# A change to a kernel

A Trainium2 kernel in Tile for eight cores. Each change is traced through the code before it is run; then its result is given, and at the end why.

## The inputs

From the reference program:

~~~python
kernel_name = 'mk_sandwich_d1_jaxref_r8_2fe901'
~~~

The reference program's inputs, by name, type and shape, before any split over the cores:

~~~text
L0_attn_x: bfloat16 [1, 2048, 128]
L0_attn_Wq: bfloat16 [128, 128]
L0_attn_Wk: bfloat16 [128, 128]
L0_attn_Wv: bfloat16 [128, 128]
L0_attn_gq: bfloat16 [8]
L0_attn_gk: bfloat16 [8]
L0_attn_Wo: bfloat16 [128, 128]
L0_attn_bo: bfloat16 [128]
L0_attn_ln_w: bfloat16 [128]
L0_attn_ln_b: bfloat16 [128]
L0_ffn_ln_gamma: bfloat16 [128]
L0_ffn_ln_beta: bfloat16 [128]
L0_ffn_router_w: bfloat16 [128, 8]
L0_ffn_gate_up_w: bfloat16 [8, 128, 1024]
L0_ffn_down_w: bfloat16 [8, 512, 128]
L0_ffn_shared_gate_up_w: bfloat16 [128, 256]
L0_ffn_shared_down_w: bfloat16 [128, 128]
~~~

## The kernel

This version passes the check below.

~~~python
import math
import numpy as np
import concourse.bass as bass
import concourse.tile as tile
from concourse import mybir
F32 = mybir.dt.float32
BF16 = mybir.dt.bfloat16
F16 = mybir.dt.float16
ACT = mybir.ActivationFunctionType
ALU = mybir.AluOpType
AX = mybir.AxisListType
NCORES = 8
D = 128
H = 16
HD = 8
TOK = 256
NT = TOK // 128
THRESH = 0.29514
SHARP = 15.0
EPS = 1e-5
E = 8
F = 512
FC = F // 128
SIG10 = 1.0 / (1.0 + math.exp(-10.0))
SIGM10 = 1.0 / (1.0 + math.exp(10.0))
ALL = [list(range(NCORES))]
GROUPS = [(0, 0, 64), (0, 64, 64), (1, 0, 64), (1, 64, 32), (1, 96, 32)]
SLOTS = 4
def input_shard_spec():
    return {"L0_attn_x": (None, ("core_a", "core_b", "hbm"), None)}
def kernel(tc, ins, outs):
    nc = tc.nc
    out = outs[0]
    pid = nc.vector.partition_id()
    NG = len(GROUPS)
    eye = np.eye(128, dtype=np.float16)
    hm = np.zeros((128, H, 32), np.float16)
    for p in range(128):
        hm[p, p // HD, :] = 1.0
    rep = np.zeros((128, 128), np.float16)
    for p in range(128):
        rep[p % HD, p] = 1.0
    iot = np.tile(np.arange(E, dtype=np.float16), (128, 1))
    eye_d = nc.inline_tensor(eye, name="eye_table")
    c16_d = nc.inline_tensor(np.concatenate([rep, hm.reshape(128, -1), iot], axis=1), name="c16_table")
    with (
        tc.sbuf_pool(name="const", bufs=1) as cst,
        tc.sbuf_pool(name="work", bufs=2) as wk,
        tc.sbuf_pool(name="sig", bufs=4) as sgp,
        tc.psum_pool(name="ps_s", bufs=3) as ps_s,
        tc.psum_pool(name="ps_m", bufs=1) as ps_m,
        tc.sbuf_pool(name="gath", bufs=1) as gp,
        tc.manual_schedule(engines={mybir.EngineType.PE, mybir.EngineType.Activation, mybir.EngineType.DVE, mybir.EngineType.Pool}),
    ):
        x_sb = cst.tile([128, NT, D], BF16, name="x_sb")
        nc.sync.dma_start(out=x_sb[:], in_=ins["L0_attn_x"][0].rearrange("(n p) d -> p n d", p=128))
        ident = cst.tile([128, 128], F16, name="ident")
        nc.scalar.dma_start(out=ident[:], in_=eye_d[:])
        wall = cst.tile([128, 3, D], BF16, name="wall")
        nc.sync.dma_start(out=wall[:, 1, :], in_=ins["L0_attn_Wk"][:, :])
        nc.scalar.dma_start(out=wall[:, 0, :], in_=ins["L0_attn_Wq"][:, :])
        lnwb = cst.tile([128, 2], BF16, name="lnwb")
        nc.sync.dma_start(out=lnwb[:, 0:1], in_=ins["L0_attn_ln_w"][:].rearrange("(p o) -> p o", o=1))
        nc.sync.dma_start(out=lnwb[:, 1:2], in_=ins["L0_attn_ln_b"][:].rearrange("(p o) -> p o", o=1))
        consts = cst.tile([128, 128 + H * 32 + E], F16, name="consts")
        nc.sync.dma_start(out=consts[:], in_=c16_d[:])
        nc.sync.dma_start(out=wall[:, 2, :], in_=ins["L0_attn_Wv"][:, :])
        rep_t = consts[0:HD, 0:128]
        hmask = consts[:, 128 : 128 + H * 32].rearrange("p (h q) -> p h q", h=H)
        iota = consts[:, 128 + H * 32 :]
        g8 = cst.tile([HD, 2], BF16, name="g8")
        nc.gpsimd.dma_start(out=g8[:, 0:1], in_=ins["L0_attn_gq"][:].rearrange("(p o) -> p o", o=1))
        nc.gpsimd.dma_start(out=g8[:, 1:2], in_=ins["L0_attn_gk"][:].rearrange("(p o) -> p o", o=1))
        mhalf = cst.tile([128, 1], F32, name="mhalf")
        nc.gpsimd.memset(mhalf[:], -0.5)
        ones = cst.tile([128, 128], F16, name="ones")
        nc.gpsimd.memset(ones[:], 1.0)
        mine = gp.tile([128, 2 * TOK], F16, name="mine")
        every = gp.tile([128, NCORES, 2 * TOK], F16, name="every")
        fin = gp.tile([128, NT, D], BF16, name="fin")
        evs = [gp.tile([m, NCORES, D], BF16, name=f"ev{g}") for g, (n, p0, m) in enumerate(GROUPS)]
        ccm = tc.collective(replica_groups=ALL, shared_outs=[every[:]] + [e[:] for e in evs], sems=1 + NG)
        cc = ccm.__enter__()
        warm = wk.tile([128, 1], F32, name="warm")
        nc.scalar.activation(out=warm[:], in_=ones[:, 0:1], func=ACT.Sqrt)
        st = wk.tile([128, NT, 6], F32, name="st")
        mv = cst.tile([128, NT, 2], F32, name="mv")
        xch = wk.tile([128, NT, D], F16, name="xch")
        for n in range(NT):
            nc.vector.bn_stats(out=st[:, n, :], in_=x_sb[:, n, :])
        for n in range(NT):
            nc.vector.bn_aggr(out=mv[:, n, :], in_=st[:, n, :])
        for n in range(NT):
            nc.vector.tensor_scalar(out=xch[:, n, :], in0=x_sb[:, n, :], scalar1=mv[:, n, 0:1], scalar2=None, op0=ALU.subtract)
        va = wk.tile([128, 2, NT], F32, name="va")
        nc.vector.tensor_scalar(out=va[:, 1, :], in0=mv[:, :, 1], scalar1=1.0 + EPS, scalar2=EPS * EPS, op0=ALU.mult, op1=ALU.add)
        nc.vector.tensor_scalar(out=va[:, 0, :], in0=mv[:, :, 1], scalar1=EPS, scalar2=None, op0=ALU.add)
        sd = wk.tile([128, 2, NT], F32, name="sd")
        nc.scalar.activation(out=sd[:], in_=va[:], func=ACT.Sqrt)
        xT_ps = ps_s.tile([128, NT, 128], F16, name="xT_ps", tag="s")
        xT = wk.tile([128, NT, 128], F16, name="xT")
        xTs = wk.tile([128, NT, 128], F16, name="xTs")
        for n in range(NT):
            nc.tensor.transpose(xT_ps[:, n, :], xch[:, n, :], ident[:])
        for n in range(NT):
            nc.vector.tensor_scalar(out=xTs[:, n, :], in0=xT_ps[:, n, :], scalar1=lnwb[:, 0:1], scalar2=None, op0=ALU.mult)
            if n == 0:
                sdh = wk.tile([128, NT], F16, name="sdh")
                nc.vector.tensor_copy(out=sdh[:], in_=sd[:, 1, :])
        sdT_ps = ps_m.tile([1, NT, 128], F16, name="sdT_ps", tag="m")
        for n in range(NT):
            nc.tensor.transpose(sdT_ps[:, n, :], sdh[:, n : n + 1], ident[:])
        sdT = wk.tile([1, NT, 128], F16, name="sdT")
        nc.vector.tensor_copy(out=sdT[:], in_=sdT_ps[:])
        bq_ps = ps_m.tile([1, 2 * D], F32, name="bq_ps", tag="acc")
        qk_ps = ps_s.tile([128, NT, 512], F32, name="qk_ps", tag="s")
        nc.tensor.matmul(qk_ps[:, 0, 0 : 2 * D], lhsT=xTs[:, 0, :], rhs=wall[:, 0:2, :], start=True, stop=False)
        nc.tensor.matmul(bq_ps[:], lhsT=lnwb[:, 1:2], rhs=wall[:, 0:2, :], start=True, stop=True)
        nc.tensor.matmul(qk_ps[:, 1, 0 : 2 * D], lhsT=xTs[:, 1, :], rhs=wall[:, 0:2, :], start=True, stop=False)
        bq = wk.tile([1, 2 * D], F16, name="bq")
        nc.scalar.copy(out=bq[:], in_=bq_ps[:])
        for n in range(NT):
            nc.tensor.matmul(qk_ps[:, n, 0 : 2 * D], lhsT=sdT[:, n, :], rhs=bq[:], start=False, stop=True)
        rs = cst.tile([128, 2, NT], F32, name="rs")
        nc.vector.reciprocal(out=rs[:], in_=sd[:])
        lim12 = wk.tile([128, NT], F32, name="lim12")
        nc.vector.tensor_scalar(out=lim12[:], in0=rs[:, 1, :], scalar1=1e12, scalar2=None, op0=ALU.mult)
        qT = cst.tile([128, TOK], F16, name="qT")
        sq = wk.tile([128, NT, 2 * H, HD], F32, name="sq")
        ss = wk.tile([128, NT, 2 * H], F32, name="ss")
        nrm = wk.tile([128, NT, 2 * H], F32, name="nrm")
        rn = wk.tile([128, NT, 2 * H], F32, name="rn")
        qkh = wk.tile([128, NT, 2 * H, HD], F16, name="qkh")
        dummy = wk.tile([128, 1], F32, name="dummy")
        qmg = [cst.tile([128, H, m], F16, name=f"qm{g}") for g, (n, p0, m) in enumerate(GROUPS)]
        def make_qm(g, h0, h1):
            n, p0, m = GROUPS[g]
            a = m // 32
            nc.vector.tensor_tensor(
                out=qmg[g][:, h0:h1, :].rearrange("p h (a q) -> p h a q", q=32),
                in0=qT[:, n * 128 + p0 : n * 128 + p0 + m].rearrange("p (o a q) -> p o a q", o=1, q=32).to_broadcast([128, h1 - h0, a, 32]),
                in1=hmask[:, h0:h1, :].unsqueeze(2).to_broadcast([128, h1 - h0, a, 32]),
                op=ALU.mult,
            )
        gk_ps = ps_s.tile([128, NT, D], F32, name="gk_ps", tag="s")
        v_sb = wk.tile([128, NT, D], F32, name="v_sb")
        bd = cst.tile([128, 2, H, HD], F16, name="bd")
        def l2_scale(n):
            nc.vector.scalar_tensor_tensor(
                out=qkh[:, n],
                in0=rn[:, n, :].unsqueeze(2).to_broadcast([128, 2 * H, HD]),
                scalar=lim12[:, n : n + 1],
                in1=qk_ps[:, n, 0 : 2 * D].rearrange("p (h d) -> p h d", d=HD),
                op0=ALU.min,
                op1=ALU.mult,
            )
        def l2_transpose(n):
            qkT_ps = ps_m.tile([128, 2, 128], F16, name="qkT_ps", tag="m")
            for t in (0, 1):
                nc.tensor.transpose(qkT_ps[:, t, :], qkh[:, n, t * H : (t + 1) * H, :].rearrange("p h d -> p (h d)"), ident[:])
            return qkT_ps
        def l2_copy(n, qkT_ps):
            nc.vector.tensor_copy(out=qT[:, n * 128 : (n + 1) * 128], in_=qkT_ps[:, 0, :])
            nc.vector.tensor_copy(out=mine[:, n * 128 : (n + 1) * 128], in_=qkT_ps[:, 1, :])
        for n in range(NT):
            nc.scalar.activation(out=sq[:, n].rearrange("p a b -> p (a b)"), in_=qk_ps[:, n, 0 : 2 * D], func=ACT.Square)
            nc.vector.tensor_reduce(out=ss[:, n, :], in_=sq[:, n], axis=AX.X, op=ALU.add)
        for n in range(NT):
            nc.scalar.activation(out=nrm[:, n, :], in_=ss[:, n, :], func=ACT.Sqrt)
        nc.scalar.activation(out=dummy[:], in_=nrm[:, NT - 1, 0:1], func=ACT.Sigmoid)
        nc.scalar.copy(out=xT[:], in_=xT_ps[:])
        nc.vector.reciprocal(out=rn[:, 0, :], in_=nrm[:, 0, :])
        l2_scale(0)
        gcol_ps = ps_m.tile([128, 2], F32, name="gcol_ps", tag="acc")
        nc.tensor.matmul(gcol_ps[:], lhsT=rep_t, rhs=g8[:], start=True, stop=True)
        gcol = cst.tile([128, 2], F32, name="gcol")
        t0_ps = l2_transpose(0)
        nc.vector.reciprocal(out=rn[:, 1, :], in_=nrm[:, 1, :])
        l2_copy(0, t0_ps)
        make_qm(0, 0, 8)
        make_qm(0, 8, 16)
        l2_scale(1)
        nc.vector.tensor_copy(out=gcol[:], in_=gcol_ps[:])
        for t in (1, 0):
            nc.vector.tensor_scalar(out=bd[:, t], in0=hmask[:, :, 0:HD], scalar1=gcol[:, t : t + 1], scalar2=None, op0=ALU.mult)
        flags = {"started": False}
        accs = {}
        kv = [mine] + [None] * (NCORES - 1)
        def unit_list(g, js):
            m = GROUPS[g][2]
            kts = [(j, n) for j in js for n in range(NT)]
            cols = [(j, n, c) for j, n in kts for c in range(0, H * m, 512)]
            return [(g, cols[i : i + 2]) for i in range(0, len(cols), 2)]
        def emit_s(u):
            g, cols = u
            ps = ps_s.tile([128, 2, 512], F32, name="s_ps", tag="s")
            q = qmg[g][:].rearrange("p h q -> p (h q)")
            for k, (j, n, c) in enumerate(cols):
                nc.tensor.matmul(ps[:, k, :], lhsT=kv[j][:, n * 128 : (n + 1) * 128], rhs=q[:, c : c + 512], start=True, stop=True)
            sg = sgp.tile([128, 2, 512], F16, name="sg")
            nc.scalar.activation(out=sg[:], in_=ps[:], func=ACT.Sigmoid, bias=-SHARP * THRESH, scale=SHARP)
            return sg
        def emit_av(u, sg):
            g, cols = u
            m = GROUPS[g][2]
            w = HD * (128 // m)
            acc = accs["acc"]
            for k, (j, n, c) in enumerate(cols):
                for b in range(4):
                    i = c // 128 + b
                    nc.tensor.matmul(
                        acc[:, g % SLOTS, i * w : (i + 1) * w],
                        lhsT=sg[:, k, b * 128 : (b + 1) * 128],
                        rhs=kv[j][:, TOK + n * 128 + i * w : TOK + n * 128 + (i + 1) * w],
                        start=not flags["started"],
                        stop=True,
                        skip_group_check=True,
                    )
                    flags["started"] = True
        EARLY = 2
        sched = []
        for g in range(EARLY):
            sched += [(u, False) for u in unit_list(g, [0])]
        NEARLY = len(sched)
        for g in range(NG):
            us = unit_list(g, range(0 if g >= EARLY else 1, NCORES))
            sched += [(u, i == len(us) - 1) for i, u in enumerate(us)]
        pend = []
        def push_s(i):
            u, last = sched[i]
            pend.append((u, emit_s(u), last))
        for n in range(NT):
            nc.tensor.matmul(qk_ps[:, n, 2 * D : 3 * D], lhsT=xT[:, n, :], rhs=wall[:, 2, :], start=True, stop=True)
        t1_ps = l2_transpose(1)
        push_s(0)
        l2_copy(1, t1_ps)
        for n in range(NT):
            nc.vector.tensor_scalar(out=v_sb[:, n, :], in0=qk_ps[:, n, 2 * D : 3 * D], scalar1=rs[:, 0, n : n + 1], scalar2=None, op0=ALU.mult)
        for n in range(NT):
            nc.tensor.matmul(gk_ps[:, n, :], lhsT=mine[:, n * 128 : (n + 1) * 128], rhs=bd[:, 1].rearrange("p h d -> p (h d)"), start=True, stop=True)
        nc.vector.tensor_tensor(out=mine[:, TOK:], in0=gk_ps[:].rearrange("p n d -> p (n d)"), in1=v_sb[:].rearrange("p n d -> p (n d)"), op=ALU.mult)
        inc = cc.remote_dma_broadcast_einops(every[:], mine[:], remote_sem=cc.sems[0], repeat="R p f -> S p R f")
        cc.wait_inc(cc.sems[0], inc, acquire=[every[:]])
        accs["acc"] = ps_m.tile([128, SLOTS, D], F32, name="acc", tag="acc")
        make_qm(1, 0, H)
        for i in range(1, NEARLY):
            push_s(i)
            if len(pend) > 2:
                pu, psg, pl = pend.pop(0)
                emit_av(pu, psg)
        last_copy = None
        for j in range(1, NCORES):
            t = cst.tile([128, 2 * TOK], F16, name=f"kv{j}")
            last_copy = nc.vector.tensor_copy(out=t[:], in_=every[:, bass.ds((pid + j) % NCORES, 1), :].rearrange("p o f -> p (o f)"))
            kv[j] = t
        def later(d):
            tc.add_manual_dep(d.ins, last_copy.ins.name, mybir.DependencyInfo(mybir.DependencyClass.Sync, mybir.DependencyReason.DATA), reason="after the gather")
        def load(shape, src, name, dt=BF16):
            t = cst.tile(shape, dt, name=name)
            later(nc.sync.dma_start(out=t[:], in_=src))
            return t
        hpms = sorted({128 // m for _, _, m in GROUPS})
        wor = {}
        for hpm in hpms:
            wt = cst.tile([128 // hpm, hpm, D], BF16, name=f"wor{hpm}")
            for i in range(H // hpm):
                later(
                    nc.sync.dma_start(
                        out=wt[i * HD : (i + 1) * HD, :, :],
                        in_=ins["L0_attn_Wo"][i * hpm * HD : (i + 1) * hpm * HD, :].rearrange("(hh d) o -> d hh o", hh=hpm),
                    )
                )
            wor[hpm] = wt
        bob = load([128, D], ins["L0_attn_bo"][:].partition_broadcast(128), "bob")
        gbb = cst.tile([128, 2], BF16, name="gbb")
        later(nc.sync.dma_start(out=gbb[:, 0:1], in_=ins["L0_ffn_ln_gamma"][:].rearrange("(p o) -> p o", o=1)))
        later(nc.sync.dma_start(out=gbb[:, 1:2], in_=ins["L0_ffn_ln_beta"][:].rearrange("(p o) -> p o", o=1)))
        rw = load([128, E], ins["L0_ffn_router_w"][:, :], "rw")
        sgu = load([128, 256], ins["L0_ffn_shared_gate_up_w"][:, :], "sgu")
        sdn = load([128, D], ins["L0_ffn_shared_down_w"][:, :], "sdn")
        guw = cst.tile([128, E, 2 * F], BF16, name="guw")
        dnw = cst.tile([128, E, FC, D], BF16, name="dnw")
        for e in range(E):
            later(nc.sync.dma_start(out=guw[:, e, :], in_=ins["L0_ffn_gate_up_w"][e]))
            later(nc.sync.dma_start(out=dnw[:, e, :, :], in_=ins["L0_ffn_down_w"][e].rearrange("(c p) d -> p c d", p=128)))
        wog, bdp, gTg = {}, {}, []
        xc = cst.tile([128, NT, D], F32, name="xc")
        boc = cst.tile([128, D], F32, name="boc")
        def setup():
            yield
            for n in range(NT):
                nc.vector.tensor_scalar(out=xc[:, n, :], in0=x_sb[:, n, :], scalar1=mv[:, n, 0:1], scalar2=None, op0=ALU.subtract)
            for hpm in hpms:
                bdp[hpm] = cst.tile([128, hpm, H // hpm, HD], F16, name=f"bdp{hpm}")
                nc.vector.tensor_copy(out=bdp[hpm][:], in_=bd[:, 0].rearrange("p (i hh) d -> p hh i d", hh=hpm))
            yield
            for g, (n, p0, m) in enumerate(GROUPS):
                yield
                hpm = 128 // m
                if g >= EARLY:
                    make_qm(g, 0, H)
                gt_ps = ps_m.tile([128, 128], F32, name="gt_ps", tag="m")
                gT = cst.tile([m, hpm, m], F32, name=f"gT{g}")
                for hh in range(hpm):
                    nc.tensor.matmul(
                        gt_ps[:m, hh * m : (hh + 1) * m],
                        lhsT=bdp[hpm][:, hh].rearrange("p i d -> p (i d)"),
                        rhs=qT[:, n * 128 + p0 : n * 128 + p0 + m],
                        start=True,
                        stop=True,
                    )
                nc.vector.tensor_copy(out=gT[:].rearrange("p a b -> p (a b)"), in_=gt_ps[:m, :])
                gTg.append(gT)
            for _ in range(4):
                yield
            for hpm in hpms:
                p = 128 // hpm
                wom = wk.tile([128, hpm], F32, name="wom", tag=f"wom{hpm}")
                nc.vector.tensor_reduce(out=wom[:p], in_=wor[hpm][:], axis=AX.X, op=ALU.add)
                nc.vector.tensor_scalar(out=wom[:p], in0=wom[:p], scalar1=1.0 / D, scalar2=None, op0=ALU.mult)
                wt = cst.tile([p, hpm, D], F16, name=f"wog{hpm}")
                nc.vector.tensor_tensor(out=wt[:], in0=wor[hpm][:], in1=wom[:p].unsqueeze(2).to_broadcast([p, hpm, D]), op=ALU.subtract)
                wog[hpm] = wt
            bom = wk.tile([128, 1], F32, name="bom")
            nc.vector.tensor_reduce(out=bom[:], in_=bob[:], axis=AX.X, op=ALU.add)
            nc.vector.tensor_scalar(out=bom[:], in0=bom[:], scalar1=1.0 / D, scalar2=None, op0=ALU.mult)
            nc.vector.tensor_scalar(out=boc[:], in0=bob[:], scalar1=bom[:], scalar2=None, op0=ALU.subtract)
        def rest(g, tail):
            n, p0, m = GROUPS[g]
            hpm = 128 // m
            P = slice(p0, p0 + m)
            acc = accs["acc"]
            cg = wk.tile([128, m], F16, name="cg", tag="cg")
            for hh in range(hpm):
                nc.vector.tensor_copy(
                    out=cg[hh * m : (hh + 1) * m, :].rearrange("p (i d) -> p i d", d=HD),
                    in_=acc[hh * m : (hh + 1) * m, g % SLOTS, :].rearrange("p (i hh d) -> p hh i d", hh=hpm, d=HD)[:, hh],
                )
            if g + SLOTS < NG:
                nc.vector.memset(acc[:, g % SLOTS, :], 0.0)
            yield
            cT_ps = ps_m.tile([128, 128], F16, name="cT_ps", tag="m")
            nc.tensor.transpose(cT_ps[:m, :], cg[:], ident)
            cT = wk.tile([128, hpm, m], F16, name="cT", tag="cT")
            nc.vector.tensor_tensor(out=cT[:m], in0=cT_ps[:m, :].rearrange("p (a b) -> p a b", a=hpm), in1=gTg[g][:], op=ALU.mult)
            yield
            a_ps = ps_m.tile([128, D], F32, name="a_ps", tag="m")
            for hh in range(hpm):
                nc.tensor.matmul(a_ps[P, :], lhsT=cT[:m, hh, :], rhs=wog[hpm][:, hh, :], start=hh == 0, stop=hh == hpm - 1)
            a = wk.tile([128, D], F32, name="a", tag=f"a{g}", bufs=1)
            nc.vector.tensor_tensor(out=a[P], in0=a_ps[P, :], in1=boc[P], op=ALU.add)
            yield
            s = wk.tile([128, 2], F32, name="s12", tag=f"s12{g}", bufs=1)
            junk = wk.tile([128, 2, D], F32, name="junk", tag="junk")
            nc.vector.scalar_tensor_tensor(out=junk[P, 0], in0=a[P], scalar=1.0 / D, in1=a[P], op0=ALU.mult, op1=ALU.mult, accum_out=s[P, 0:1])
            nc.vector.scalar_tensor_tensor(out=junk[P, 1], in0=a[P], scalar=2.0 / D, in1=xc[P, n, :], op0=ALU.mult, op1=ALU.mult, accum_out=s[P, 1:2])
            v1 = wk.tile([128, 1], F32, name="v1", tag="v1")
            nc.gpsimd.tensor_scalar(out=v1[P], in0=s[P, 0:1], scalar1=1.0, scalar2=EPS, op0=ALU.mult, op1=ALU.add)
            r1 = wk.tile([128, 1], F32, name="r1", tag="r1")
            nc.gpsimd.tensor_tensor(out=r1[P], in0=v1[P], in1=mhalf[P], op=ALU.pow)
            yield
            v2 = wk.tile([128, 2], F32, name="v2", tag="v2")
            nc.vector.scalar_tensor_tensor(out=v2[P, 0:1], in0=s[P, 0:1], scalar=r1[P], in1=s[P, 1:2], op0=ALU.mult, op1=ALU.add)
            nc.vector.scalar_tensor_tensor(out=v2[P, 1:2], in0=v2[P, 0:1], scalar=r1[P], in1=mv[P, n, 1:2], op0=ALU.mult, op1=ALU.add)
            r2 = wk.tile([128, 2], F32, name="r2", tag="r2")
            nc.gpsimd.tensor_scalar(out=r2[P, 0:1], in0=v2[P, 1:2], scalar1=1.0 + EPS, scalar2=EPS * EPS, op0=ALU.mult, op1=ALU.add)
            nc.gpsimd.tensor_tensor(out=r2[P, 1:2], in0=r2[P, 0:1], in1=mhalf[P], op=ALU.pow)
            x1c = wk.tile([128, D], F32, name="x1c", tag=f"x1c{g}", bufs=1)
            nc.vector.scalar_tensor_tensor(out=x1c[P], in0=a[P], scalar=r1[P], in1=xc[P, n, :], op0=ALU.mult, op1=ALU.add)
            yield
            xb = wk.tile([128, D], F16, name="xb", tag="xb")
            nc.vector.tensor_scalar(out=xb[P], in0=x1c[P], scalar1=r2[P, 1:2], scalar2=None, op0=ALU.mult)
            yield
            bT_ps = ps_m.tile([128, 128], F16, name="bT_ps", tag="m")
            nc.tensor.transpose(bT_ps[:, :m], xb[P], ident[P, p0 : p0 + m])
            bT = wk.tile([128, 128], F16, name="bT", tag=f"bT{g}", bufs=1)
            nc.vector.tensor_scalar(out=bT[:, :m], in0=bT_ps[:, :m], scalar1=gbb[:, 0:1], scalar2=gbb[:, 1:2], op0=ALU.mult, op1=ALU.add)
            yield
            combT = wk.tile([128, E, 128], F16, name="bTc", tag=f"bTc{g}", bufs=1)
            def gate_mm(gu, es):
                nf = FC if es[0] < E else 1
                for k, e in enumerate(es):
                    for f in range(nf):
                        lw = guw[:, e, f * 128 : (f + 1) * 128] if e < E else sgu[:, 0:128]
                        o = (k * nf + f) * m
                        nc.tensor.matmul(gu[:, 0, o : o + m], lhsT=lw, rhs=bT[:, :m], start=True, stop=True)
            def up_mm(gu, es):
                nf = FC if es[0] < E else 1
                for k, e in enumerate(es):
                    for f in range(nf):
                        lw = guw[:, e, F + f * 128 : F + (f + 1) * 128] if e < E else sgu[:, 128:256]
                        o = (k * nf + f) * m
                        nc.tensor.matmul(gu[:, 1, o : o + m], lhsT=lw, rhs=combT[:, e, :m] if e < E else bT[:, :m], start=True, stop=True)
            def sig_part(gu, w):
                sgm = wk.tile([128, 512], F16, name="sgm", tag="sgm")
                nc.scalar.activation(out=sgm[:, :w], in_=gu[:, 0, :w], func=ACT.Sigmoid)
                nc.vector.tensor_scalar(out=sgm[:, :w], in0=sgm[:, :w], scalar1=SIGM10, scalar2=None, op0=ALU.max)
                b = wk.tile([128, 512], F16, name="b", tag="b")
                nc.vector.scalar_tensor_tensor(out=b[:, :w], in0=gu[:, 0, :w], scalar=-10.0, in1=sgm[:, :w], op0=ALU.max, op1=ALU.mult)
                return b
            def h_part(gu, b, w):
                h = wk.tile([128, 512], BF16, name="h", tag=f"h{g}", bufs=3)
                nc.vector.scalar_tensor_tensor(out=h[:, :w], in0=b[:, :w], scalar=10.0 * SIG10, in1=gu[:, 1, :w], op0=ALU.min, op1=ALU.mult)
                return h
            def router():
                l_ps = ps_m.tile([128, E], F32, name="l_ps", tag="m")
                nc.tensor.matmul(l_ps[P], lhsT=bT[:, :m], rhs=rw[:], start=True, stop=True)
                mx = wk.tile([128, 8], F32, name="mx", tag="mx")
                nc.vector.max(out=mx[P], in_=l_ps[P])
                ix = wk.tile([128, 8], mybir.dt.uint32, name="ix", tag="ix")
                nc.vector.max_index(out=ix[P], in_max=mx[P], in_values=l_ps[P])
                ixf = wk.tile([128, 2], F32, name="ixf", tag="ixf")
                nc.vector.tensor_copy(out=ixf[P], in_=ix[P, 0:2])
                return mx, ixf
            def router_weights(mx, ixf):
                w2 = wk.tile([128, 2], F32, name="w2", tag="w2")
                nc.scalar.activation(out=w2[P, 0:1], in_=mx[P, 1:2], func=ACT.Sigmoid, bias=mx[P, 0:1], scale=-1.0)
                nc.scalar.activation(out=w2[P, 1:2], in_=mx[P, 0:1], func=ACT.Sigmoid, bias=mx[P, 1:2], scale=-1.0)
                cm = wk.tile([128, 2, E], F32, name="cm", tag="cm")
                for i in range(2):
                    nc.vector.tensor_scalar(out=cm[P, i], in0=iota[P], scalar1=ixf[P, i : i + 1], scalar2=w2[P, i : i + 1], op0=ALU.is_equal, op1=ALU.mult)
                comb = wk.tile([128, E], F16, name="comb", tag="comb")
                nc.vector.tensor_tensor(out=comb[P], in0=cm[P, 0], in1=cm[P, 1], op=ALU.add)
                dg = wk.tile([128, E, 128], F16, name="dg", tag="dg")
                nc.vector.tensor_tensor(
                    out=dg[P, :, :m],
                    in0=comb[P].unsqueeze(2).to_broadcast([m, E, m]),
                    in1=ident[P, p0 : p0 + m].rearrange("p (o q) -> p o q", o=1).to_broadcast([m, E, m]),
                    op=ALU.mult,
                )
                return dg
            def spread(dg):
                cb = ps_m.tile([128, 512], F32, name="cb", tag="m")
                cbv = cb[:, : E * m].rearrange("p (e q) -> p e q", e=E)
                nc.tensor.matmul(cbv, lhsT=ones[P, :], rhs=dg[P, :, :m], start=True, stop=True)
                nc.vector.tensor_tensor(
                    out=combT[:, :, :m],
                    in0=cbv,
                    in1=bT[:, :m].rearrange("p (o q) -> p o q", o=1).to_broadcast([128, E, m]),
                    op=ALU.mult,
                )
            be = 128 // m
            batches = [[E]] + [list(range(i, i + be)) for i in range(0, E, be)]
            ffn = None
            bursts = []
            pend_y = []
            def y_burst():
                nonlocal ffn
                mm = []
                for es, h in pend_y:
                    nf = FC if es[0] < E else 1
                    for k, e in enumerate(es):
                        for f in range(nf):
                            o = (k * nf + f) * m
                            mm.append((h[:, o : o + m], dnw[:, e, f, :] if e < E else sdn[:]))
                pend_y.clear()
                y = ps_m.tile([128, D], F32, name="y_ps", tag="m")
                for i, (l, r) in enumerate(mm):
                    nc.tensor.matmul(y[P, :], lhsT=l, rhs=r, start=i == 0, stop=i == len(mm) - 1)
                new = wk.tile([128, D], F32, name="ffn", tag=f"ffn{g}", bufs=2)
                if ffn is None:
                    nc.vector.tensor_copy(out=new[P], in_=y[P, :])
                else:
                    nc.vector.tensor_tensor(out=new[P], in0=y[P, :], in1=ffn[P], op=ALU.add)
                ffn = new
            nmm = 0
            rt = router()
            yield
            dg = router_weights(*rt)
            yield
            ready = []
            for i, es in enumerate(batches):
                w = len(es) * (FC if es[0] < E else 1) * m
                gu = ps_s.tile([128, 2, 512], F32, name="gu_ps", tag="s")
                gate_mm(gu, es)
                if i == 1:
                    spread(dg)
                up_mm(gu, es)
                if nmm >= 16:
                    y_burst()
                    nmm = 0
                b = sig_part(gu, w)
                pend_y.append((es, h_part(gu, b, w)))
                nmm += w // m
                yield
                yield
            y_burst()
            yield
            st6 = wk.tile([128, 6], F32, name="st6", tag="st6")
            nc.vector.bn_stats(out=st6[P], in_=ffn[P])
            m2 = wk.tile([128, 2], F32, name="m2", tag="m2")
            nc.vector.bn_aggr(out=m2[P], in_=st6[P])
            r3 = wk.tile([128, 2], F32, name="r3", tag="r3")
            nc.gpsimd.tensor_scalar(out=r3[P, 0:1], in0=m2[P, 1:2], scalar1=1.0, scalar2=EPS, op0=ALU.mult, op1=ALU.add)
            nc.gpsimd.tensor_tensor(out=r3[P, 1:2], in0=r3[P, 0:1], in1=mhalf[P], op=ALU.pow)
            xr = wk.tile([128, D], F32, name="xr", tag=f"xr{g}", bufs=1)
            nc.vector.tensor_scalar(out=xr[P], in0=x1c[P], scalar1=mv[P, n, 0:1], scalar2=None, op0=ALU.add)
            yield
            z = wk.tile([128, D], F32, name="z", tag="z")
            nc.vector.tensor_scalar(out=z[P], in0=ffn[P], scalar1=m2[P, 0:1], scalar2=r3[P, 1:2], op0=ALU.subtract, op1=ALU.mult)
            nc.vector.tensor_tensor(out=fin[P, n, :], in0=z[P], in1=xr[P], op=ALU.add)
            yield
            if not tail:
                yield
            ev = evs[g]
            k = cc.remote_dma_broadcast_einops(ev[:], fin[P, n, :], remote_sem=cc.sems[1 + g], repeat="R p f -> S p R f")
            cc.wait_inc(cc.sems[1 + g], k, acquire=[ev[:]])
            nc.sync.dma_start(out=out[0].rearrange("(r t) d -> t r d", r=NCORES)[n * 128 + p0 : n * 128 + p0 + m], in_=ev[:])
        running = [setup()]
        def step():
            for r in list(running):
                if next(r, "end") == "end":
                    running.remove(r)
        def pop_av():
            pu, psg, pl = pend.pop(0)
            emit_av(pu, psg)
            if pl:
                running.append(rest(pu[0], pu[0] == NG - 1))
        for i in range(NEARLY, len(sched)):
            push_s(i)
            if len(pend) > 2:
                pop_av()
            step()
        while pend:
            pop_av()
        while running:
            step()
        ccm.__exit__(None, None, None)
~~~

## The check

Each version is built for the chip and then run in the instruction-level simulator with its race detector on. The run must end, and the outputs must be finite and agree with the reference within bounds. A version can fail by a data race, a semaphore race, a deadlock, NaN or inf, wrong values, a read of memory that it has not written, or a refusal by the build. The simulator fills memory that was never written with NaN and refuses most reads of bytes that still belong to an earlier tile. Tile gives a tile its slot at its first write; tiles of one tag take their slots in the order in which the code first writes them, while other ready work may be reordered; a deadlock over slots is found when the kernel is built.

## Change 1, to the kernel above

~~~diff
--- before.py
+++ after.py
@@ -24,7 +24,7 @@
 SIG10 = 1.0 / (1.0 + math.exp(-10.0))
 SIGM10 = 1.0 / (1.0 + math.exp(10.0))
 ALL = [list(range(NCORES))]
-GROUPS = [(0, 0, 64), (0, 64, 64), (1, 0, 64), (1, 64, 32), (1, 96, 32)]
+GROUPS = [(0, 0, 64), (0, 64, 64), (1, 0, 64), (1, 64, 64)]
 SLOTS = 4
 def input_shard_spec():
     return {"L0_attn_x": (None, ("core_a", "core_b", "hbm"), None)}
@@ -336,8 +336,6 @@
                     out=cg[hh * m : (hh + 1) * m, :].rearrange("p (i d) -> p i d", d=HD),
                     in_=acc[hh * m : (hh + 1) * m, g % SLOTS, :].rearrange("p (i hh d) -> p hh i d", hh=hpm, d=HD)[:, hh],
                 )
-            if g + SLOTS < NG:
-                nc.vector.memset(acc[:, g % SLOTS, :], 0.0)
             yield
             cT_ps = ps_m.tile([128, 128], F16, name="cT_ps", tag="m")
             nc.tensor.transpose(cT_ps[:m, :], cg[:], ident)
@@ -349,7 +347,6 @@
                 nc.tensor.matmul(a_ps[P, :], lhsT=cT[:m, hh, :], rhs=wog[hpm][:, hh, :], start=hh == 0, stop=hh == hpm - 1)
             a = wk.tile([128, D], F32, name="a", tag=f"a{g}", bufs=1)
             nc.vector.tensor_tensor(out=a[P], in0=a_ps[P, :], in1=boc[P], op=ALU.add)
-            yield
             s = wk.tile([128, 2], F32, name="s12", tag=f"s12{g}", bufs=1)
             junk = wk.tile([128, 2, D], F32, name="junk", tag="junk")
             nc.vector.scalar_tensor_tensor(out=junk[P, 0], in0=a[P], scalar=1.0 / D, in1=a[P], op0=ALU.mult, op1=ALU.mult, accum_out=s[P, 0:1])
@@ -391,15 +388,17 @@
                         lw = guw[:, e, F + f * 128 : F + (f + 1) * 128] if e < E else sgu[:, 128:256]
                         o = (k * nf + f) * m
                         nc.tensor.matmul(gu[:, 1, o : o + m], lhsT=lw, rhs=combT[:, e, :m] if e < E else bT[:, :m], start=True, stop=True)
-            def sig_part(gu, w):
-                sgm = wk.tile([128, 512], F16, name="sgm", tag="sgm")
+            def sigma(gu, w):
+                sgm = wk.tile([128, 512], F16, name="sgm", tag=f"sgm{g}", bufs=3)
                 nc.scalar.activation(out=sgm[:, :w], in_=gu[:, 0, :w], func=ACT.Sigmoid)
+                return sgm
+            def b_part(gu, sgm, w):
                 nc.vector.tensor_scalar(out=sgm[:, :w], in0=sgm[:, :w], scalar1=SIGM10, scalar2=None, op0=ALU.max)
-                b = wk.tile([128, 512], F16, name="b", tag="b")
+                b = wk.tile([128, 512], F16, name="b", tag="b", bufs=4)
                 nc.vector.scalar_tensor_tensor(out=b[:, :w], in0=gu[:, 0, :w], scalar=-10.0, in1=sgm[:, :w], op0=ALU.max, op1=ALU.mult)
                 return b
             def h_part(gu, b, w):
-                h = wk.tile([128, 512], BF16, name="h", tag=f"h{g}", bufs=3)
+                h = wk.tile([128, 512], BF16, name="h", tag=f"h{g}", bufs=5)
                 nc.vector.scalar_tensor_tensor(out=h[:, :w], in0=b[:, :w], scalar=10.0 * SIG10, in1=gu[:, 1, :w], op0=ALU.min, op1=ALU.mult)
                 return h
             def router():
@@ -441,51 +440,84 @@
                 )
             be = 128 // m
             batches = [[E]] + [list(range(i, i + be)) for i in range(0, E, be)]
-            ffn = None
-            bursts = []
-            pend_y = []
-            def y_burst():
-                nonlocal ffn
-                mm = []
-                for es, h in pend_y:
+            hs = []
+            def y_mms():
+                for es, h in hs:
                     nf = FC if es[0] < E else 1
                     for k, e in enumerate(es):
                         for f in range(nf):
                             o = (k * nf + f) * m
-                            mm.append((h[:, o : o + m], dnw[:, e, f, :] if e < E else sdn[:]))
-                pend_y.clear()
-                y = ps_m.tile([128, D], F32, name="y_ps", tag="m")
-                for i, (l, r) in enumerate(mm):
-                    nc.tensor.matmul(y[P, :], lhsT=l, rhs=r, start=i == 0, stop=i == len(mm) - 1)
-                new = wk.tile([128, D], F32, name="ffn", tag=f"ffn{g}", bufs=2)
-                if ffn is None:
-                    nc.vector.tensor_copy(out=new[P], in_=y[P, :])
-                else:
-                    nc.vector.tensor_tensor(out=new[P], in0=y[P, :], in1=ffn[P], op=ALU.add)
-                ffn = new
-            nmm = 0
+                            yield h[:, o : o + m], dnw[:, e, f, :] if e < E else sdn[:]
+            def width(es):
+                return len(es) * (FC if es[0] < E else 1) * m
+            def new_gu():
+                return ps_s.tile([128, 2, 512], F32, name="gu_ps", tag="s")
             rt = router()
-            yield
-            dg = router_weights(*rt)
-            yield
-            ready = []
-            for i, es in enumerate(batches):
-                w = len(es) * (FC if es[0] < E else 1) * m
-                gu = ps_s.tile([128, 2, 512], F32, name="gu_ps", tag="s")
-                gate_mm(gu, es)
-                if i == 1:
-                    spread(dg)
-                up_mm(gu, es)
-                if nmm >= 16:
-                    y_burst()
-                    nmm = 0
-                b = sig_part(gu, w)
-                pend_y.append((es, h_part(gu, b, w)))
-                nmm += w // m
-                yield
-                yield
-            y_burst()
-            yield
+            if not tail:
+                gu = new_gu()
+                gate_mm(gu, batches[0])
+                up_mm(gu, batches[0])
+                sgm = sigma(gu, width(batches[0]))
+                yield
+                dg = router_weights(*rt)
+                hs.append((batches[0], h_part(gu, b_part(gu, sgm, width(batches[0])), width(batches[0]))))
+                yield
+                spread(dg)
+                yield
+                prev = None
+                for es in batches[1:]:
+                    gu = new_gu()
+                    gate_mm(gu, es)
+                    up_mm(gu, es)
+                    sgm = sigma(gu, width(es))
+                    if prev is not None:
+                        pe_, pg, ps_ = prev
+                        hs.append((pe_, h_part(pg, b_part(pg, ps_, width(pe_)), width(pe_))))
+                    prev = (es, gu, sgm)
+                    yield
+                pe_, pg, ps_ = prev
+                hs.append((pe_, h_part(pg, b_part(pg, ps_, width(pe_)), width(pe_))))
+                yield
+                yT_ps = ps_m.tile([128, 128], F32, name="yT_ps", tag="m")
+                mms = list(y_mms())
+                for i, (h, wd) in enumerate(mms):
+                    nc.tensor.matmul(yT_ps[:, :m], lhsT=wd, rhs=h, start=i == 0, stop=i == len(mms) - 1)
+                yT = wk.tile([128, 128], F16, name="yT", tag="yT")
+                nc.vector.tensor_copy(out=yT[:, :m], in_=yT_ps[:, :m])
+                yield
+                ffn_ps = ps_m.tile([128, 128], F16, name="ffn_ps", tag="m")
+                nc.tensor.transpose(ffn_ps[P], yT[:, :m], ident[:])
+                ffn = wk.tile([128, D], F32, name="ffn", tag="ffn")
+                nc.vector.tensor_copy(out=ffn[P], in_=ffn_ps[P])
+                yield
+            else:
+                gus = []
+                for es in batches[:3]:
+                    gu = new_gu()
+                    gate_mm(gu, es)
+                    gus.append(gu)
+                up_mm(gus[0], batches[0])
+                sgs = [sigma(gus[0], width(batches[0]))]
+                dg = router_weights(*rt)
+                sgs += [sigma(gus[i], width(batches[i])) for i in (1, 2)]
+                bs = [b_part(gus[0], sgs[0], width(batches[0]))]
+                spread(dg)
+                bs.append(b_part(gus[1], sgs[1], width(batches[1])))
+                for i, es in enumerate(batches):
+                    if 1 <= i < 3:
+                        up_mm(gus[i], es)
+                    elif i >= 3:
+                        gus.append(new_gu())
+                        gate_mm(gus[i], es)
+                        up_mm(gus[i], es)
+                        sgs.append(sigma(gus[i], width(es)))
+                    if len(bs) <= i:
+                        bs.append(b_part(gus[i], sgs[i], width(es)))
+                    hs.append((es, h_part(gus[i], bs[i], width(es))))
+                ffn = ps_m.tile([128, 128], F32, name="y_ps", tag="m")
+                mms = list(y_mms())
+                for i, (h, wd) in enumerate(mms):
+                    nc.tensor.matmul(ffn[P, :], lhsT=h, rhs=wd, start=i == 0, stop=i == len(mms) - 1)
             st6 = wk.tile([128, 6], F32, name="st6", tag="st6")
             nc.vector.bn_stats(out=st6[P], in_=ffn[P])
             m2 = wk.tile([128, 2], F32, name="m2", tag="m2")
@@ -493,13 +525,12 @@
             r3 = wk.tile([128, 2], F32, name="r3", tag="r3")
             nc.gpsimd.tensor_scalar(out=r3[P, 0:1], in0=m2[P, 1:2], scalar1=1.0, scalar2=EPS, op0=ALU.mult, op1=ALU.add)
             nc.gpsimd.tensor_tensor(out=r3[P, 1:2], in0=r3[P, 0:1], in1=mhalf[P], op=ALU.pow)
-            xr = wk.tile([128, D], F32, name="xr", tag=f"xr{g}", bufs=1)
+            xr = wk.tile([128, D], F32, name="xr", tag="xr")
             nc.vector.tensor_scalar(out=xr[P], in0=x1c[P], scalar1=mv[P, n, 0:1], scalar2=None, op0=ALU.add)
             yield
             z = wk.tile([128, D], F32, name="z", tag="z")
             nc.vector.tensor_scalar(out=z[P], in0=ffn[P], scalar1=m2[P, 0:1], scalar2=r3[P, 1:2], op0=ALU.subtract, op1=ALU.mult)
             nc.vector.tensor_tensor(out=fin[P, n, :], in0=z[P], in1=xr[P], op=ALU.add)
-            yield
             if not tail:
                 yield
             ev = evs[g]
@@ -515,12 +546,14 @@
             pu, psg, pl = pend.pop(0)
             emit_av(pu, psg)
             if pl:
-                running.append(rest(pu[0], pu[0] == NG - 1))
+                r = rest(pu[0], pu[0] == NG - 1)
+                next(r)
+                running.append(r)
         for i in range(NEARLY, len(sched)):
             push_s(i)
+            step()
             if len(pend) > 2:
                 pop_av()
-            step()
         while pend:
             pop_av()
         while running:
~~~

### Trace

1. The hunks in order.
- `GROUPS` goes from five entries to four, all m=64; NG, `evs`, `qmg`, `cc.sems` (now 5), `hpms` and the tail group follow.
- The memset of `acc[:, g % SLOTS, :]` goes.
- One `yield` between `a` and `s` goes.
- `sig_part` becomes `sigma` and `b_part`; `sgm{g}` has bufs=3, `b` bufs=4, `h{g}` bufs=5.
- The FFN loop becomes two branches. Non-tail: one-batch lag (`prev`), then `yT_ps`, `yT`, `ffn_ps`, `ffn`. Tail: three `gu` tiles at once, and `ffn` is a PSUM tile `y_ps`.
- `xr` shares one tag; a `yield` after `fin` goes.
- `pop_av` runs the first segment of `rest` at once, and `step()` moves ahead of the pop.

2. Groups. The four cover rows 0-63 and 64-127 of both n, so 4*64 = 256 tokens, and each output DMA writes its own 64 rows. `hpms` is {2}, so `wor[2]` is [64,2,128] and every lookup uses hpm=2. `sems=1 + NG` gives indices 0..4, and the last used is `1+3`. Group 3 uses P=64:128, a slice that group 1 already has. `E*m` = 512 fp32 in `cb`, exactly one bank. The shapes agree.

3. Does `acc` still start clean without the memset? It ran only for `g + SLOTS < NG`, which is 4 < 4 at g=0: never. Four slots of 128 fp32 make one 2 KiB bank. The single `start=True` matmul has M=128, so it clears the bank's bits on all four quadrants. By the Trainium skill's PSUM page, later matmuls overwrite where the bit is clear and add where it is set. Each group's columns i*16, i=0..7, lie in its own slot. The first touch overwrites, so nothing stale remains.

4. Schedule counts. H*m = 1024 gives one unit per (j,n). Early units: 4. Then 14, 14, 16, 16; 64 in all. Before the loop `pend` holds units 2 and 3, so iteration i pops unit i-2. Last units are 17, 31, 47, 63, popped at i=19, 33, 49 and after the loop. Non-tail `rest` has segments 0..18: segment 6 router and first `gu`, 8 spread, 9-12 batches, 13 last `h`, 14 `yT`, 15 transpose, 16 statistics, 17 `fin`, 18 broadcast.
Group 0 runs segment k at i=19+k, ending at 37; group 1 reaches segment 6 at 39 and ends at 51; group 2 reaches 6 at 55.
`setup` does groups 0..3 at i=7..10 and the `wog` work at i=14. `wog` is first used at i=21, and `qmg[2]` at push 32. All are written before use.

5. Can non-tail `gu` tiles close a cycle in tag `s`, three slots of two banks? Around segments 9-11 the write order is gu1, s, gu2, s, gu3, s. The fourth of these needs gu1's slot at worst. gu1's last reader, `h_part(pg, ...)`, is emitted in segment 10, right after `sigma(gu2)` and before that push. gu3 needs the first s, freed by its sigmoid. The last s needs gu2, freed in segment 11 before it. At segment 6 the shared-expert `gu` is held over one push and freed in segment 7. FFN segments of two groups do not overlap by step 4. There is no point where PE waits on a release that stands behind its own result.

6. Does the tail's trio meet a `gu` held by group 2? After the loop group 2 has run segment 14. Its last `gu` was freed in segment 13. Joint steps give group 2 segments 15, 16, 17, 18 beside group 3 segments 1, 2, 3, 4. Group 3 runs segment 6 two steps later, alone, and no push remains. All three slots become free through earlier sigmoids.
Inside, `gus[3]` takes the slot of `gus[0]`, whose `h_part` is emitted at i=0; `gus[4]` takes that of `gus[1]`, read at i=1. Both precede the new gates.

7. Tag `m` has one slot. `l_ps` is read by `max` and `max_index` within `router`, before `cb`. `yT_ps` is copied before `ffn_ps`; `ffn_ps` is copied in its own segment. `y_ps` lives across a yield, up to `z`. Would another generator ask for `m` then? Group 2 is finished and the tail asks for no more, so the tail cannot block itself there. Total PSUM is 6 + 2 = 8 banks as before.

8. SBUF slots. The tail writes `sgs[0..2]`; `sgs[3]` reuses slot 0, read by `b_part` before the loop, and `sgs[4]` reuses slot 1, also read. `hs` keeps five tiles and `h{g}` has five slots. `b` holds at most two unread. `xr`, `ffn` and `yT` have two slots, and each is consumed before a third group writes. Growth of `sgm`, `b`, `h` is 10+2+5 KiB per partition, offset by the dropped group's buffers, small against the total.

9. Operands of the new path. `lhsT=wd` [128 f,128 d], `rhs=h` [128 f,64] gives [128 d,64] in fp32, bf16 on both sides. Its 33 matmuls are consecutive, start on the first only. The copy to F16 and transpose with `ident` give [64,128] in F16 at P, equal to the input dtype and an even contiguous run. `ffn[P]` then reads the same partitions. In the tail `lhsT=h`, `rhs=wd` gives [64,128] at P directly, and VectorE reads it as the sole PSUM input of `bn_stats` and `tensor_scalar`. `b_part` and `h_part` each have one PSUM input. GpSimd sees SBUF only.
Does the F16 rounding of `yT` matter? It is about 5e-4 relative before a normalisation and a bf16 output; the value range is not shown, but it starts from normalised inputs.

10. Order of data. `up_mm` for experts reads `combT`, written by `spread`; non-tail this is segment 8 before 9, tail before loop i=1. Batch [E] reads `bT` only, so its early `up_mm` needs no `combT`. `sgm` is written by ScalarE and then clamped in place by VectorE; Tile tracks both. The `a`-to-`s` pair without a yield is a tracked dependency on the same tile. `cg` directly after the last `acc` matmul is likewise tracked per bank.

11. The broadcast keeps its own `ev` and its own semaphore per group, and follows `fin` by tracked access. Dropping yields moves only the emission point.

12. Weighing. No certain fault appears. The riskiest new access is the tail's three simultaneous `gu` tiles with `y_ps` held over a yield; step 6's counts close it, as group 2 ends two steps before the tail takes them. A residual doubt is the F16 `yT` range. The forecast is that the version passes.

Verdict before the run: it passes the check (chance of passing: 88 in 100).

### Result

The version passed the check.

## Why change 1 passed

A near version deadlocked:

~~~text
concourse.bass_interp.DeadlockException: Deadlock detected!
Tile cT_ps_976 (needed by I-977, InstMatmult from kernel.py::341) is waiting for a slot of tag 'm' of pool 'ps_m' (bufs=1); all of that tag's slots are held by ffn_ps_965.
If the tiles on a line above must be live at the same time, raise bufs= for their tag or give some of them another tag.
Core 0, ins I-979, InstTensorTensor from kernel.py::343 deadlocked waiting for instruction I-977, InstMatmult from kernel.py::341 to complete in instruction I-979
Core 0, ins I-980, InstMatmult from kernel.py::211 deadlocked waiting for instruction I-977, InstMatmult from kernel.py::341 to start in instruction I-980
[cut]
~~~

From that version to this one:

~~~diff
--- before.py
+++ after.py
@@ -486,6 +486,9 @@
                 nc.vector.tensor_copy(out=yT[:, :m], in_=yT_ps[:, :m])
                 yield
-                ffn = ps_m.tile([128, 128], F16, name="ffn_ps", tag="m")
-                nc.tensor.transpose(ffn[P], yT[:, :m], ident[:])
+                ffn_ps = ps_m.tile([128, 128], F16, name="ffn_ps", tag="m")
+                nc.tensor.transpose(ffn_ps[P], yT[:, :m], ident[:])
+                ffn = wk.tile([128, D], F32, name="ffn", tag="ffn")
+                nc.vector.tensor_copy(out=ffn[P], in_=ffn_ps[P])
+                yield
             else:
                 gus = []
~~~

The place most likely to break is the single slot of tag `m` in `ps_m` (bufs=1). Two `rest` generators overlap at the end of one group's FFN. Unit 17 is popped at i=19 and unit 31 at i=33, so at i=34 `step()` runs group 0's final transpose and then, in the same step, group 1's `cT_ps`. Groups 2 and 3 meet the same way in the first step after the loop.

This version copies `ffn_ps` to the SBUF tile `ffn` at once, `nc.vector.tensor_copy(out=ffn[P], in_=ffn_ps[P])`, before it yields. The slot's last reader is thus emitted ahead of `cT_ps`.

In the near version `ffn` was the PSUM tile itself and its last reader, `z`, stood after the `yield` that follows `xr`. The message says `cT_ps_976` waits while the slot is held by `ffn_ps_965`; I-979, the VectorE multiply on `cT_ps`, waits for I-977. `z` comes behind I-979 in VectorE's program order, so the cycle closes. The message does not print `z`; the code places it, one segment after the transpose. A PE matmul, I-980, is queued behind I-977. It comes from line 211, the matmul of `emit_av`, and no `emit_av` follows group 3's `cT_ps` after the loop. Inside the loop only i=34 has this overlap, since group 1's `z` is emitted at i=49 and group 2's `cT_ps` at i=50. The pair is therefore groups 0 and 1.

The rule comes from the message: tiles live together need separate slots. The tail keeps `y_ps` in PSUM over a yield safely, because it runs alone by then.

On a chip. No chip run of this version is shown, and a pass in the simulator leaves that open.

The trace in hindsight. The forecast was right. Step 7 decided it: "`ffn_ps` is copied in its own segment". Step 6 lists the overlap, group 2's segment 15 beside group 3's segment 1, but does not tie it to tag `m`. By step 4's own numbers groups 0 and 1 also overlap so at i=34.

No step's conclusion is false. One sentence of step 6, "All three slots become free through earlier sigmoids", is inexact: taken in write order, one of the three slots was last held by group 2's `gu` of segment 12, which its `h_part` frees in segment 13, as the same step says. Recounted: 64 units, last ones 17, 31, 47, 63; segments 0 to 18; 33 matmuls; 8 banks; SBUF growth 10+2+5 KiB.

Step 12 ranks the tail's three `gu` tiles as riskiest; the near version broke at `ffn_ps` instead. Step 9's remark on F16 `yT` rested partly on a guess about values; the pass settles it for the test's inputs.

To carry over. When interleaved generators share a one-slot PSUM tag, check that each tile's last reader is emitted before the yield at which another generator writes that tag, above all where one group's end overlaps the next group's start.
